# A change to a kernel

A Trainium2 kernel in raw Bass. Each change is traced through the code before it is run; then its result is given, and at the end why.

## The inputs

From the reference program:

~~~python
kernel_name = 'mk_vit_tower_d1_tok_img256_r4_03af98'
~~~

The reference program's inputs, by name, type and shape:

~~~text
x: float32 [4, 1, 1024, 64]
L0_tok_d_gamma_batched: float32 [1024, 1024]
L0_tok_Wq: float32 [64, 64]
L0_tok_bq: float32 [64]
L0_tok_Wk: float32 [64, 64]
L0_tok_bk: float32 [64]
L0_tok_Wv: float32 [64, 64]
L0_tok_bv: float32 [64]
L0_tok_Wo: float32 [64, 64]
L0_tok_bo: float32 [64]
L0_tok_prelu_a: float32 []
L0_attn_qkv_w: float32 [64, 192]
L0_attn_qkv_b: float32 [192]
L0_attn_proj_w: float32 [64, 64]
L0_attn_proj_b: float32 [64]
L0_attn_rpb_table: float32 [127, 8]
L0_ffn_gamma: float32 [64]
L0_ffn_beta: float32 [64]
L0_ffn_Wr: float32 [64, 8]
L0_ffn_br: float32 [8]
L0_ffn_W1: float32 [8, 64, 128]
L0_ffn_b1: float32 [8, 128]
L0_ffn_W2: float32 [8, 128, 64]
L0_ffn_b2: float32 [8, 64]
~~~

## The kernel

This version passes the check below. Parts that the changes do not touch are left out, as marked.

~~~python
import numpy as np
import concourse.bass as bass
from concourse import mybir
from contextlib import ExitStack
def vit_tower_kernel(nc, x_t, gamma_t, tok_pack, aug_pack, wide_pack, b2_rows, rpb_rev, out):
    fp32 = mybir.dt.float32
    bf16 = mybir.dt.bfloat16
    ALU = mybir.AluOpType
    ACT = mybir.ActivationFunctionType
    AX = mybir.AxisListType.X
    P = 128
    D, N_ALL = x_t.shape
    T = gamma_t.shape[0]
    B = N_ALL // T
    NT = T // P
    HALF = T // 2
    NH, RPB = rpb_rev.shape
    DH = D // NH
    G = B * NH
    PARTS = 3
    E = b2_rows.shape[0] // PARTS
    HID = wide_pack.shape[0]
    MAXROW = 96
    RING = 4
    VC = 32
    FW = 2 * P
    CH = 512
    NCH = N_ALL // CH
    KX = 96
    EPS = 1e-5
    SCALE = float(DH) ** -0.5
    LOWEST = -3.0e38
    RT = N_ALL // P // 2
    ds = bass.ds
    qk_scratch = nc.dram_tensor("qk_parts", [G, 2, PARTS, DH, T], bf16).ap()
    v_scratch = nc.dram_tensor("v_padded", [G, P, NT * VC], fp32).ap()
    f_scratch = nc.dram_tensor("bias_parts", [G, PARTS, FW], bf16).ap()
    out_v = out.rearrange("(n p) d -> p n d", p=P)
    ctx = ExitStack()
    with ctx:
        def sb(name, shape, dt):
            return ctx.enter_context(nc.sbuf_tensor(name, shape, dt))
        def sem(name):
            return ctx.enter_context(nc.semaphore(name))
# ... lines 45 to 47 left out
        A = D + 1
# ... lines 49 to 61 left out
        proj2 = sb("proj2", [P, P], fp32)
        wr_pad = sb("wr_pad", [D + 1, VC], fp32)
# ... lines 64 to 73 left out
        ident_b = sb("ident_b", [P, P], bf16)
# ... lines 75 to 78 left out
        ones_done = sb("ones_done", [P, 1], fp32)
        inv_d = sb("inv_d", [P, NT], fp32)
        eps_s = sb("eps_s", [P, NT], fp32)
        zeros = sb("zeros", [P, NT], fp32)
        half_pow = sb("half_pow", [P, NT], fp32)
        qk_scale = sb("qk_scale", [P, 1], fp32)
        g_t = sb("g_t", [KX, 2, T], fp32)
# ... lines 86 to 97 left out
        var = sb("var", [P, 2, NT], fp32)
        varm = sb("varm", [P, 2, NT], fp32)
        vare = sb("vare", [P, 2, NT], fp32)
        rstd = sb("rstd", [P, 2, NT], fp32)
        shrink = sb("shrink", [P, 2, 4, NT], fp32)
        vv_t = sb("vv_t", [P, HALF], fp32)
        hn_t = sb("hn_t", [D + 1, T], fp32)
        qk_h = sb("qk_h", [P, T], bf16)
# ... lines 106 to 124 left out
        lg = sb("lg", [P, B * NT, E], fp32)
# ... lines 126 to 136 left out
        w_top2 = sb("w_top2", [P, B * NT], fp32)
        w_full = sb("w_full", [P, B * NT, E], fp32)
        w_rest = sb("w_rest", [P, B * NT, E], fp32)
        w_p = sb("w_p", [P, B * NT, PARTS, E], bf16)
        xn_all = gamma_sb[0:D + 1, 0:N_ALL // T, :].rearrange("p b t -> p (b t)")
        wt_all = gamma_sb[:, NT // 2:NT // 2 + N_ALL // (2 * T), :].rearrange("p b t -> p (b t)").bitcast(bf16)
        hid = probs[:, 0:2, :]
# ... lines 144 to 146 left out
        ps = ctx.enter_context(nc.psum_tensor("ps", [P, 8, 512], fp32))
# ... lines 148 to 183 left out
        vare_ready = sem("vare_ready")
        rstd_ready = sem("rstd_ready")
# ... lines 186 to 221 left out
        xn_turned = sem("xn_turned")
        xn_ready = sem("xn_ready")
# ... lines 224 to 226 left out
        lg_read = sem("lg_read")
        gap_ready = sem("gap_ready")
        e_gap_ready = sem("e_gap_ready")
        w_split = sem("w_split")
        w_turned = sem("w_turned")
        w_t_copied = sem("w_t_copied")
# ... lines 233 to 239 left out
        out_ready = sem("out_ready")
        route_seq = sem("route_seq")
        res_seq = sem("res_seq")
        rec_ready = sem("rec_ready")
        norm_seq = sem("norm_seq")
        y_seq = sem("y_seq")
        shrink_seq = sem("shrink_seq")
        out_stored = [sem(f"out_stored{i}") for i in range(2)]
        N_OPERANDS = PARTS + 2
        S1A, S2A, PVB, MISC = 0, 4, 6, 7
        max_ps = ps[:, MISC, :].bitcast(bf16)[0:PARTS * NT, 4 * P:5 * P]
        FIRST_SCORES = {0: 1, 3: 2, 5: 1, 7: 1, 9: 1, 11: 1, 13: 2, 15: 7}
        FIRST_MAXIMA = {0: 1, 5: 1, 8: 2, 10: 4, 14: 1, 15: 7}
# ... lines 253 to 290 left out
            def send_max_rows(n, u):
                sp.wait_ge(max_copied, n + 1)
                sp.dma_start(q_ring[MAXROW:MAXROW + PARTS, u, :], max_t[:, :]).then_inc(max_rows[u], 16)
            for b in range(B):
                def store_parts(i, parts):
                    for qk in range(2):
                        sp.dma_start(qk_scratch[NH * b:NH * (b + 1), qk, i, :, :],
                                     parts[D * qk:D * qk + D, :]).then_inc(qk_stored[i], 16)
# ... lines 299 to 320 left out
            def attend_sp(it, first, last):
                for u in range(RING):
                    if not (last and u == RING - 1):
                        send_max_rows(it * RING + (u + 1), (u + 1) % RING)
                    if not (first and u == 0) and not (last and u > 0):
                        sp.wait_ge(o_copied[(u - 1) % RING], it + (2 if u else 1))
                        load_head(it * RING + (u - 1 + RING), (u - 1) % RING)
# ... lines 328 to 339 left out
        def _(pool):
            seq = [0]
            def after(ins):
                seq[0] += 1
                ins.then_inc(pool_seq, 1)
                pool.wait_ge(pool_seq, seq[0])
            gp = nc.gpsimd
            def ones_where(m, base, pattern, mult):
                return gp.affine_select(out=m, in_=m, compare_op=ALU.not_equal, fill=1.0, base=base,
                                        pattern=pattern, channel_multiplier=mult)
# ... lines 350 to 353 left out
                after(gp.memset(m, value))
            after(gp.memset(v_pad[:, :, :, :], 0.0))
            after(gp.memset(v_pad[:, :, :, DH:DH + 1], 1.0))
            for m, value in ((hn_t[D:D + 1, :], 1.0), (proj2[:, :], 0.0), (wr_pad[:, :], 0.0)):
                after(gp.memset(m, value))
            gp.memset(flip_b[:, :], 0.0).then_inc(pads_ready, 1)
            pool.wait_ge(pads_ready, 1)
            for m in (ident_b[:, :], pair_sum[:, :], pick[:, :, :]):
                after(gp.memset(m, 0.0))
# ... lines 363 to 366 left out
            for i in range(PARTS):
                after(ones_where(pick[:, :, :], -E * i, [[-1, E], [0, HID]], 1))
            gp.memset(ones_done[:, :], 0.0).then_inc(consts_ready, 1)
            pool.wait_ge(tables_ready, 1)
            def power(n):
                par = n % 2
                pool.wait_ge(var_ready, n + 1)
                gp.tensor_tensor(varm[:, par, :], var[:, par, :], inv_d[:, :], ALU.mult).then_inc(vare_ready, 1)
                pool.wait_ge(vare_ready, n * 2 + 1)
                gp.tensor_tensor(vare[:, par, :], varm[:, par, :], eps_s[:, :], ALU.add).then_inc(vare_ready, 1)
                pool.wait_ge(vare_ready, n * 2 + 2)
                return gp.tensor_tensor(rstd[:, par, :], vare[:, par, :], half_pow[:, :], ALU.pow)
            for b in range(B):
                power(b).then_inc(rstd_ready, 1)
            def split_maxima(g2):
                for v in range(2):
                    g = g2 * 2 + v
                    pool.wait_ge(s1_reduced[0], g * (NT // 2) + NT // 2)
                    pool.wait_ge(s1_reduced[1], g * (NT // 2) + NT // 2)
                    pool.wait_ge(max_turned[v], g2 + 1)
                    k = g * 3
                    def step(n, ins):
                        ins.then_inc(max_seq, 1)
                        pool.wait_ge(max_seq, k + n)
                    p0, p1, p2 = (max_p[:, v, i, :] for i in range(PARTS))
                    step(1, gp.tensor_tensor(p0, nmax[:, v, :], zeros[:, :], ALU.add))
                    step(2, gp.tensor_tensor(max_rest[:, v, :], nmax[:, v, :], p0, ALU.subtract))
                    step(3, gp.tensor_tensor(p1, max_rest[:, v, :], zeros[:, :], ALU.add))
                    gp.tensor_tensor(p2, max_rest[:, v, :], p1, ALU.subtract).then_inc(max_split, 1)
            split_maxima(0)
            pool.wait_ge(h_ready, B)
            gp.memset(wt_all, 0.0).then_inc(wt_cleared, 1)
            pool.wait_ge(wt_cleared, 1)
            gp.memset(xn_all[D:D + 1, :], 1.0).then_inc(wt_cleared, 1)
            pool.wait_ge(wt_cleared, 2)
            with pool.Fori(1, G // 2) as g2:
                split_maxima(g2)
            for b in range(B):
                n, par = B + b, (B + b) % 2
                step = [5 * b]
                def then(ins):
                    step[0] += 1
                    ins.then_inc(shrink_seq, 1)
                    pool.wait_ge(shrink_seq, step[0])
                then(power(n))
                w = shrink[:, par]
                then(gp.tensor_tensor(w[:, 0, :], rstd[:, par, :], rstd[:, par, :], ALU.mult))
                then(gp.tensor_tensor(w[:, 1, :], w[:, 0, :], varm[:, par, :], ALU.mult))
                then(gp.tensor_tensor(w[:, 2, :], w[:, 1, :], eps_s[:, :], ALU.add))
                then(gp.tensor_tensor(w[:, 3, :], w[:, 2, :], half_pow[:, :], ALU.pow))
                gp.tensor_tensor(rstd[:, par, :], rstd[:, par, :], w[:, 3, :], ALU.mult).then_inc(rstd_ready, 1)
        @block.scalar
        def _(act):
            A = nc.scalar
            def square(n):
                act.wait_ge(xc_ready, n + 1)
                act.wait_ge(var_ready, n)
                A.activation(sq[:, :, :], xc[:, n % 2, :, :], ACT.Square).then_inc(sq_ready, 1)
            def flat(a, b, rows=P):
                return ps[0:rows, a:b, :].rearrange("p a n -> p (a n)")
            def leave_g(b):
                act.wait_ge(g_projected, b + 1)
                if b >= 2:
                    act.wait_ge(tok_scored, (b - 1) * 2 * NT)
                A.activation(g_t[:, b % 2, :], flat(4, 6, KX), ACT.Copy).then_inc(g_copied, 1)
                act.wait_ge(vt_projected, b + 1)
                act.wait_ge(v_turned, b)
                A.activation(vt_s[:, :], ps[:, 6, :], ACT.Copy).then_inc(vt_copied, 1)
            def leave_v(b):
                act.wait_ge(v_turned, b + 1)
                if b >= 2:
                    act.wait_ge(tok_summed, (b - 1) * 2 * NT)
                A.activation(v_s[:, b % 2, :, :].rearrange("p (j c) d -> p c j d", j=2),
                             ps[:, 7, :].rearrange("p (c j d) -> p c j d", j=2, d=D),
                             ACT.Copy).then_inc(v_copied, 1)
# ... lines 442 to 447 left out
            def max_rows_copy(turned, par, sent, sent_slot):
                act.wait_ge(max_turned[par], turned + 1)
                if sent is not None:
                    act.wait_ge(max_rows[sent_slot], sent)
                A.activation(max_t[:, :], max_ps, ACT.Copy).then_inc(max_copied, 1)
# ... lines 453 to 492 left out
            def output_copy(g, u):
                act.wait_ge(pv_done[3], g * (NT // 4) + 1)
                act.wait_ge(o_turned, g - 1)
                A.activation(o_t[:, :], ps[:, PVB, 0:2 * P], ACT.Copy).then_inc(o_copied[(u - 1) % RING], 1)
# ... lines 497 to 515 left out
            def logits_copy(h):
                act.wait_ge(routed, 2 * h + 2)
                act.wait_ge(lg_turned, h)
                A.activation(lg_t[:, :], ps[:, 7 if h else 4, :], ACT.Copy).then_inc(lg_t_copied, 1)
            def xn_copy(b):
                act.wait_ge(xn_turned, b + 1)
                for j in range(2):
                    rows = slice(D * j, D * (j + 1))
                    last = A.activation(xn_all[0:D, T * b + HALF * j:T * b + HALF * (j + 1)], ps[rows, 1, :],
                                        ACT.Identity, scale=gam_c[0:D, :], bias=bet_c[0:D, :])
                last.then_inc(xn_ready, 1)
            def exp_gap(h):
                act.wait_ge(gap_ready, h + 1)
                A.activation(e_gap[:, RT * h:RT * (h + 1)], gap[:, RT * h:RT * (h + 1)], ACT.Exp
                             ).then_inc(e_gap_ready, 1)
            def weights_copy(b):
                act.wait_ge(w_turned, b + 1)
                A.activation(wt_all[0:PARTS * E, T * b:T * (b + 1)],
                             ps[:, 4 + b if b < 2 else 7, :].bitcast(bf16)[0:PARTS * E, 0:T],
                             ACT.Copy).then_inc(w_t_copied, 1)
            act.wait_ge(wt_cleared, 2)
            logits_copy(0)
# ... lines 538 to 541 left out
            xn_copy(B - 2)
            square(2 * B - 1)
            exp_gap(0)
            xn_copy(B - 1)
            for b in range(2):
                weights_copy(b)
            def leave_ye(n):
                for k in (2, 3):
                    act.wait_ge(down_done[k], n * 2 + 2)
                act.wait_ge(ffn_done, n)
                A.activation(ye_t[:, :], ps[:, 6, :], ACT.Copy).then_inc(ye_copied, 1)
            def experts_act(c2, first):
                for i in range(2):
                    n = c2 * 2 + i
                    for e2 in range(E // 2):
                        act.wait_ge(up_done, n * (E // 2) + (e2 + 1))
                        if not (first and i == 0 and e2 < 2):
                            act.wait_ge(hid_scaled[(2 * e2 - 3) % 4], n * 2 + e2 // 2)
                        A.activation(hid[:, e2 % 2, :], flat(2 * (e2 % 2), 2 * (e2 % 2) + 2),
                                     ACT.Gelu).then_inc(hid_ready[e2 % 2], 1)
                        if e2 == 0 and not (first and i == 0):
                            leave_ye(n - 1)
                        if first and i == 0 and e2 == 0:
                            logits_copy(1)
                        if first and i == 0 and e2 == 2:
                            exp_gap(1)
                        if first and i == 1 and e2 < 2:
                            weights_copy(2 + e2)
            experts_act(0, True)
            with act.Fori(1, NCH // 2) as c2:
                experts_act(c2, False)
            leave_ye(NCH - 1)
        @block.vector
        def _(dve):
            V = nc.vector
            def chain(counter, base):
                count = [0]
                def step(ins):
                    count[0] += 1
                    ins.then_inc(counter, 1)
                    dve.wait_ge(counter, base + count[0])
                return step
            V.memset(wqk[:, :], 0.0)
            V.memset(wvo[:, :], 0.0).then_inc(w_cleared, 1)
            V.memset(x_all[D:KX, 0:T], 1.0).then_inc(x_ones, 1)
            for m, value in ((half_pow, -0.5), (inv_d, 1.0 / D), (eps_s, EPS), (zeros, 0.0)):
                V.memset(m[:, :], value)
            V.memset(qk_scale[0:D, :], SCALE)
            V.memset(qk_scale[D:P, :], 1.0).then_inc(tables_ready, 1)
# ... lines 591 to 613 left out
            def over_d(m):
                return m.rearrange("p (m o) -> p m o", o=1).to_broadcast([P, NT, D])
            def norm_center(src, n):
                par = n % 2
                step = chain(norm_seq, 2 * n)
                step(V.tensor_reduce(mean[:, par, :], src, AX, ALU.add))
                step(V.tensor_scalar(nmean[:, par, :], mean[:, par, :], -1.0 / D, None, ALU.mult))
                V.tensor_tensor(xc[:, par, :, :], src, over_d(nmean[:, par, :]), ALU.add).then_inc(xc_ready, 1)
            def norm_var(n):
                dve.wait_ge(sq_ready, n + 1)
                V.tensor_reduce(var[:, n % 2, :], sq[:, :, :], AX, ALU.add).then_inc(var_ready, 1)
            def norm_scale(n):
                dve.wait_ge(rstd_ready, n + 1)
                dve.wait_ge(xc_ready, n + 1)
                if n >= B:
                    V.tensor_tensor(hn[:, n % 2, :, :].rearrange("p (c j) d -> p j c d", j=2),
                                    xc[:, n % 2, :, :].rearrange("p (j c) d -> p j c d", j=2),
                                    rstd[:, n % 2, :].rearrange("p (j c o) -> p j c o", j=2, o=1
                                                                ).to_broadcast([P, 2, NT // 2, D]),
                                    ALU.mult).then_inc(hn_ready, 1)
                    return
                V.tensor_tensor(hn[:, n % 2, :, :], xc[:, n % 2, :, :], over_d(rstd[:, n % 2, :]),
                                ALU.mult).then_inc(hn_ready, 1)
            def row_max(g, s, par):
                dve.wait_ge(s1_ready, g * NT + (s + 1))
                bank = S1A + 2 * (s % 2)
                V.tensor_reduce(nmax[:, par, s:s + 1], ps[:, bank:bank + 2, :].rearrange("p a n -> p (a n)"),
                                AX, ALU.max, negate=True).then_inc(s1_reduced[s % 2], 1)
# ... lines 642 to 693 left out
            def normalize(n):
                dve.wait_ge(o_turned, n + 1)
                o_v = ps[:, MISC, 0:2 * P].rearrange("p (c j x) -> p c j x", c=2, x=VC)
                rec_v = o_rec[:, :].rearrange("p (c j o) -> p c j o", c=2, o=1)
                V.reciprocal(rec_v, o_v[:, :, :, DH:DH + 1]).then_inc(rec_ready, 1)
                dve.wait_ge(rec_ready, n + 1)
                V.tensor_tensor(attn[:, :, ds(n * DH, DH)].rearrange("p (j c) d -> p c j d", c=2),
                                o_v[:, :, :, 0:DH], rec_v.to_broadcast([P, 2, NT // 2, DH]),
                                ALU.mult).then_inc(o_normed, 1)
            def attention_copy(b):
                dve.wait_ge(ao_turned, b + 1)
                V.tensor_copy(ao_t[:, :], ps[:, 0, :]).then_inc(ao_t_copied, 1)
            def projection_copy(b):
                dve.wait_ge(proj_done, b + 1)
                V.tensor_scalar(pt_s[:, :], ps[:, 2, :], proj_b, None, ALU.add).then_inc(pt_copied, 1)
            def residual_center(b):
                h_b = h_all[:, NT * b:NT * (b + 1), :]
                dve.wait_ge(pt_turned, b + 1)
                V.tensor_tensor(h_b.rearrange("p (j c) d -> p c j d", j=2), h_b.rearrange("p (j c) d -> p c j d", j=2),
                                ps[:, 3, :].rearrange("p (c j d) -> p c j d", j=2, d=D),
                                ALU.add).then_inc(res_seq, 1)
                dve.wait_ge(res_seq, b + 1)
                norm_center(h_b, B + b)
            def square_var(b):
                par = (B + b) % 2
                dve.wait_ge(xc_ready, B + b + 1)
                V.tensor_tensor(sq[:, :, :], xc[:, par, :, :], xc[:, par, :, :], ALU.mult).then_inc(sq_ready, 1)
                norm_var(B + b)
            def scale_xn(b):
                norm_scale(B + b)
                dve.wait_ge(wt_cleared, 2)
                dve.wait_ge(xn_turned, b + 1)
                for j in range(2):
                    rows = slice(D * j, D * (j + 1))
                    last = V.tensor_scalar(xn_all[0:D, T * b + HALF * j:T * b + HALF * (j + 1)], ps[rows, 1, :],
                                           gam_c[0:D, :], bet_c[0:D, :], ALU.mult, ALU.add)
                last.then_inc(xn_ready, 1)
            WITHIN = {(2, 0): [(attention_copy, 0)], (2, 1): [(projection_copy, 0)], (2, 2): [(residual_center, 0)],
                      (2, 3): [(square_var, 0), (attention_copy, 1)], (2, 5): [(projection_copy, 1)],
                      (2, 6): [(residual_center, 1)], (2, 7): [(square_var, 1)],
                      (3, 0): [(scale_xn, 0)], (3, 1): [(attention_copy, 2)], (3, 2): [(projection_copy, 2)],
                      (3, 3): [(residual_center, 2)], (3, 4): [(square_var, 2)], (3, 6): [(scale_xn, 1)]}
            def attend_dve(it, first, last):
                for u in range(RING):
                    g = it * RING + u
                    for s in range(NT):
                        if not (last and u >= RING - 2):
                            if s == 0:
                                dve.wait_ge(max_split, g + 1)
                            row_max(g + 2, s, u % 2)
                        if s == 5 and not (first and u == 0):
                            normalize(g - 1)
                        for stage, b in WITHIN.get((u, s), []) if last else []:
                            stage(b)
# ... lines 748 to 753 left out
            def tiles(m, h):
                return m[:, RT * h:RT * (h + 1)]
            def tiles_e(m, h):
                return m[:, RT * h:RT * (h + 1), :]
            def over_e(m, h):
                return tiles(m, h).rearrange("p (m o) -> p m o", o=1).to_broadcast([P, RT, E])
            def first_of(logits, top, hot, h):
                step(V.tensor_reduce(tiles(top, h), tiles_e(logits, h), AX, ALU.max))
                step(V.tensor_tensor(tiles_e(eq, h), tiles_e(logits, h), over_e(top, h), ALU.is_equal))
                step(V.tensor_tensor(tiles_e(eq, h), tiles_e(eq, h), tiles_e(rank, h), ALU.mult))
                step(V.tensor_reduce(tiles(rk, h), tiles_e(eq, h), AX, ALU.max))
                step(V.tensor_tensor(tiles_e(hot, h), tiles_e(rank, h), over_e(rk, h), ALU.is_equal))
            def route_first(h):
                dve.wait_ge(lg_turned, h + 1)
                lg_v = ps[:, 7 if h else 5, :].rearrange("p (c t x) -> p c t x", t=4, x=VC)[:, :, :, 0:E]
                step(V.tensor_copy(tiles_e(lg, h).rearrange("p (t c) e -> p c t e", t=4), lg_v))
                first_of(lg, top1, hot1, h)
            def route_second(h):
                step(V.scalar_tensor_tensor(out=tiles_e(lg2, h), in0=tiles_e(hot1, h), scalar=LOWEST,
                                            in1=tiles_e(lg, h), op0=ALU.mult, op1=ALU.add))
                first_of(lg2, top2, hot2, h)
                V.tensor_tensor(tiles(gap, h), tiles(top2, h), tiles(top1, h), ALU.subtract).then_inc(gap_ready, 1)
            def route_weights(h):
                dve.wait_ge(e_gap_ready, h + 1)
                step(V.tensor_scalar(tiles(den, h), tiles(e_gap, h), 1.0, None, ALU.add))
                step(V.reciprocal(tiles(w_top1, h), tiles(den, h)))
                step(V.tensor_tensor(tiles(w_top2, h), tiles(w_top1, h), tiles(e_gap, h), ALU.mult))
                step(V.tensor_tensor(tiles_e(hot1, h), tiles_e(hot1, h), over_e(w_top1, h), ALU.mult))
                step(V.tensor_tensor(tiles_e(hot2, h), tiles_e(hot2, h), over_e(w_top2, h), ALU.mult))
                step(V.tensor_tensor(tiles_e(w_full, h), tiles_e(hot1, h), tiles_e(hot2, h), ALU.add))
            def route_parts(h):
                p0, p1, p2 = (w_p[:, RT * h:RT * (h + 1), i, :] for i in range(PARTS))
                step(V.tensor_copy(p0, tiles_e(w_full, h)))
                step(V.tensor_tensor(tiles_e(w_rest, h), tiles_e(w_full, h), p0, ALU.subtract))
                step(V.tensor_copy(p1, tiles_e(w_rest, h)))
                V.tensor_tensor(p2, tiles_e(w_rest, h), p1, ALU.subtract).then_inc(w_split, 1)
            route_first(0)
            norm_scale(2 * B - 2)
            residual_center(B - 1)
# ... lines 793 to 797 left out
            def residual(n, i, stored):
                dve.wait_ge(ffn_done, n + 1)
                if stored is not None:
                    dve.wait_ge(out_stored[i], stored)
                V.tensor_tensor(out_s[:, i, :, :], ps[:, 7, 0:CH // P * D].rearrange("p (m d) -> p m d", d=D),
                                h_all[:, ds(n * (CH // P), CH // P), :], ALU.add).then_inc(out_ready, 1)
            def experts_dve(c2, first):
                for i in range(2):
                    n = c2 * 2 + i
                    for e in range(E):
                        dve.wait_ge(hid_ready[(e // 2) % 2], n * 2 + (e // 4 + 1))
                        dve.wait_ge(spread_done, n * E + (e + 1))
                        if not (first and i == 0 and e < 4):
                            dve.wait_ge(down_done[e % 4], n * 2 + e // 4)
                        V.tensor_tensor(hid_w[:, e % 4, :], hid[:, (e // 2) % 2, CH * (e % 2):CH * (e % 2 + 1)],
                                        ps[:, 4 + e % 2, :], ALU.mult).then_inc(hid_scaled[e % 4], 1)
                        if first and i == 0 and e in (1, 3, 5, 6):
                            {1: route_first, 3: route_second, 5: route_weights, 6: route_parts}[e](1)
                        if e == 3 and not (first and i == 0):
                            residual(n - 1, 1 - i, None if first else c2 * 16 + (1 if i else -15))
            experts_dve(0, True)
# ... lines 819 to 822 left out
        def _(pe):
            mm = nc.tensor.matmul
            def turn_four(dst_bank, src, done):
                for c in range(NT // 2):
                    last = nc.tensor.transpose(ps[:, dst_bank, P * c:P * (c + 1)], src[:, P * c:P * (c + 1)],
                                               ident[:, :])
                last.then_inc(done, 1)
            def turn(src, bank, done):
                for m in range(NT):
                    c = m % (NT // 2)
                    last = nc.tensor.transpose(ps[0:D, bank + m // (NT // 2), P * c:P * (c + 1)], src(m), ident[:, :])
                last.then_inc(done, 1)
# ... lines 835 to 851 left out
            def turn_v(b):
                pe.wait_ge(vt_copied, b + 1)
                if b >= 2:
                    pe.wait_ge(y_read, b - 1)
                turn_four(7, vt_s, v_turned)
# ... lines 857 to 860 left out
            def score(at):
                b, u = at // (2 * NT), at % (2 * NT)
                s, j = u // 2, u % 2
                if u == 0:
                    pe.wait_ge(g_copied, b + 1)
                if at >= 3:
                    pe.wait_ge(tok_gated, at - 2)
                mm(ps[:, at % 3, :], x_all[:, T * b + P * s:T * b + P * (s + 1)],
                   g_t[:, b % 2, HALF * j:HALF * (j + 1)], start=True, stop=True).then_inc(tok_scored, 1)
            def retain(at):
                b, u = at // (2 * NT), at % (2 * NT)
                s, j = u // 2, u % 2
                if u == 0:
                    pe.wait_ge(v_copied, b + 1)
                    pe.wait_ge(ret_copied, b)
                pe.wait_ge(tok_gated, at + 1)
                mm(ps[D * j:D * (j + 1), 3, :], v_s[:, b % 2, s, :], gated[:, at % 4, :], start=(s == 0),
                   stop=(s == NT - 1)).then_inc(tok_summed, 1)
# ... lines 879 to 889 left out
            def turn_maxima(g, par):
                pe.wait_ge(max_split, g + 1)
                nc.tensor.transpose(max_ps, max_p[:, par, :, :].rearrange("p a m -> p (a m)"),
                                    ident_b[:, :]).then_inc(max_turned[par], 1)
# ... lines 894 to 965 left out
            def values(it, g, m, u):
                if m == 0 and not (isinstance(g, int) and g == 0):
                    pe.wait_ge(o_copied[(u - 1) % RING], it + (2 if u else 1))
                for j in range(2):
                    pe.wait_ge(exp_done[j], g * NT + (m + 2))
                for j in range(4):
                    last = mm(ps[VC * j:VC * (j + 1), PVB, 0:2 * P], v_ring[:, u, m, :],
                              probs[:, m % 4, 2 * P * j:2 * P * (j + 1)], start=(m == 0), stop=(m == NT - 1))
                last.then_inc(pv_done[m % 4], 1)
            def turn_output(before, copied, maxima):
                pe.wait_ge(o_copied[before], copied)
                pe.wait_ge(max_copied, maxima)
                for c in range(2):
                    last = nc.tensor.transpose(ps[:, MISC, P * c:P * (c + 1)], o_t[:, P * c:P * (c + 1)], ident[:, :])
                last.then_inc(o_turned, 1)
            def turn_attention(b):
# ... lines 982 to 988 left out
                last.then_inc(ao_turned, 1)
            def project_attention(b):
                pe.wait_ge(ao_t_copied, b + 1)
                mm(ps[:, 2, :], proj2[:, :], ao_t[:, :], start=True, stop=True).then_inc(proj_done, 1)
            def turn_projection(b):
                pe.wait_ge(pt_copied, b + 1)
                pe.wait_ge(res_seq, b)
                turn_four(3, pt_s, pt_turned)
            def turn_norm(b):
                pe.wait_ge(hn_ready, B + b + 1)
                pe.wait_ge(xn_ready, b)
                for c in range(NT // 2):
                    last = nc.tensor.transpose(ps[:, 1, P * c:P * (c + 1)],
                                               hn[:, b % 2, 2 * c:2 * c + 2, :].rearrange("p m d -> p (m d)"),
                                               ident[:, :])
                last.then_inc(xn_turned, 1)
            def logits(b):
                pe.wait_ge(xn_ready, b + 1)
                for j in range(2):
                    t = 2 * (b % 2) + j
                    last = mm(ps[VC * t:VC * (t + 1), 7 if b >= 2 else 4, :], wr_pad[:, :],
                              xn_all[:, T * b + HALF * j:T * b + HALF * (j + 1)], start=True, stop=True)
                last.then_inc(routed, 1)
            def turn_logits(h):
                pe.wait_ge(lg_t_copied, h + 1)
                turn_four(7 if h else 5, lg_t, lg_turned)
            def turn_weights(b):
                pe.wait_ge(w_split, b // 2 + 1)
                if b == 3:
                    pe.wait_ge(w_t_copied, 3)
                for m in range(NT):
                    last = nc.tensor.transpose(
                        ps[:, 4 + b if b < 2 else 7, :].bitcast(bf16)[0:PARTS * E, P * m:P * (m + 1)],
                        w_p[:, NT * b + m, :, :].rearrange("p a e -> p (a e)"), ident_b[:, :])
                last.then_inc(w_turned, 1)
            WITHIN = {(2, 0): [(turn_attention, 0)], (2, 1): [(project_attention, 0)], (2, 3): [(turn_projection, 0)],
                      (2, 4): [(turn_attention, 1)], (2, 5): [(project_attention, 1)],
                      (2, 7): [(turn_projection, 1)], (3, 1): [(turn_norm, 0)], (3, 2): [(turn_attention, 2)],
                      (3, 3): [(project_attention, 2)], (3, 5): [(turn_projection, 2)], (3, 7): [(turn_norm, 1)]}
            def attend_pe(it, first, last):
                for u in range(RING):
                    g = it * RING + u
                    ahead = not (last and u >= RING - 2)
                    start, end = first and u == 0, last and u == RING - 1
                    pe.wait_ge(max_rows[u], it * 16 + 16)
                    pe.wait_ge(values_loaded[u], it * 16 + 16)
                    if ahead:
                        pe.wait_ge(operands[(u + 2) % RING],
                                   (it + (u + 2) // RING) * (16 * N_OPERANDS) + 16 * N_OPERANDS)
                    for s in range(NT):
                        scores_by_key(g, s, u)
                        if s == 1 and not start:
                            values(it, g - 1, NT - 1, (u - 1) % RING)
                        if ahead:
                            scores_by_query(g + 2, s, (u + 2) % RING)
                        if s == 0 and not start:
                            values(it, g - 1, NT - 2, (u - 1) % RING)
                        if s > 1:
                            values(it, g, s - 2, u)
                        if s == 1 and not end:
                            if not (first and u < 2):
                                pe.wait_ge(o_normed, g - 1)
                            turn_maxima(g + 1, (u + 1) % 2)
                        if s == 4 and end:
                            pe.wait_ge(o_normed, g - 1)
                        if s == 4 and not start:
                            turn_output((u - 1) % RING, it + (2 if u else 1), G if end else g + 2)
                        for stage, b in WITHIN.get((u, s), []) if last else []:
                            stage(b)
# ... lines 1058 to 1073 left out
            project_attention(B - 1)
            turn_norm(B - 2)
            turn_projection(B - 1)
            turn_norm(B - 1)
            for b in range(2):
                turn_weights(b)
            pe.wait_ge(w_t_copied, 2)
            pe.wait_ge(xn_ready, B)
            def down(n, e):
                pe.wait_ge(hid_scaled[e % 4], n * 2 + (e // 4 + 1))
                mm(ps[D * (e % 2):D * (e % 2 + 1), 6, :], w2_s[:, e, :], hid_w[:, e % 4, :],
                   start=(e < 2), stop=(e >= E - 2)).then_inc(down_done[e % 4], 1)
            def finish(n, first):
                if not first:
                    pe.wait_ge(out_ready, n)
                pe.wait_ge(ye_copied, n + 1)
                for t in range(CH // P):
                    y_out = ps[:, 7, D * t:D * (t + 1)]
                    for k in range(PARTS):
                        mm(y_out, wt_all[:, ds(n * CH + t * P, P)], b2_p[:, k, :], start=(k == 0), stop=False)
                    last = mm(y_out, ye_t[:, P * t:P * (t + 1)], pair_sum[:, :], start=False, stop=True)
                last.then_inc(ffn_done, 1)
            def experts_pe(c2, first):
                for i in range(2):
                    n = c2 * 2 + i
                    start = first and i == 0
                    for e2 in range(E // 2):
                        if not (start and e2 < 2):
                            pe.wait_ge(hid_ready[e2 % 2], n * 2 + e2 // 2)
                        for k in range(2):
                            last = mm(ps[:, 2 * (e2 % 2) + k, :], w1_a[:, 2 * e2 + k, :], xn_all[:, ds(n * CH, CH)],
                                      start=True, stop=True)
                        last.then_inc(up_done, 1)
                        for e in (2 * e2, 2 * e2 + 1):
                            if not (start and e < 2):
                                pe.wait_ge(hid_scaled[(e - 2) % 4], n * 2 + (e + 2) // 4)
                            mm(ps[:, 4 + e % 2, :], pick[:, e, :], wt_all[:, ds(n * CH, CH)], start=True,
                               stop=True).then_inc(spread_done, 1)
                        for k in range(2):
                            if e2:
                                if e2 == 1 and k == 0 and not start:
                                    pe.wait_ge(ye_copied, n)
                                down(n, 2 * e2 - 2 + k)
                            elif not start:
                                down(n - 1, E - 2 + k)
                        if start and e2 == 0:
                            for b in range(2, B):
                                logits(b)
                        if start and e2 == 1:
                            turn_logits(1)
                        if first and i == 1 and e2 < 2:
                            turn_weights(2 + e2)
                        if e2 == 1 and not start:
                            if first:
                                pe.wait_ge(w_t_copied, B)
                            finish(n - 1, first and i == 1)
            experts_pe(0, True)
            with pe.Fori(1, NCH // 2) as c2:
                experts_pe(c2, False)
            for k in range(2):
                down(NCH - 1, E - 2 + k)
            finish(NCH - 1, False)
def kernel(**inputs):
# ... lines 1137 to 1143 left out
    def aug(w, bias):
        return np.concatenate([w, bias.reshape(1, -1)], axis=0)
    def twice(w):
        return np.concatenate([w.reshape(w.shape[0], -1)] * 2, axis=0)
# ... lines 1148 to 1166 left out
    for name, v in arrays.items():
        v = np.ascontiguousarray(v)
        feeds[name] = v
        args.append(nc.dram_tensor(name, v.shape, mybir.dt.from_np(v.dtype), kind="ExternalInput").ap())
    out = nc.dram_tensor("out", (x.size // x.shape[-1], x.shape[-1]), mybir.dt.float32, kind="ExternalOutput").ap()
# ... lines 1172 to 1175 left out
~~~

## The check

Each version is built for the chip and then run in the instruction-level simulator with its race detector on. The run must end, and the outputs must be finite and agree with the reference within bounds. A version can fail by a data race, a semaphore race, a deadlock, NaN or inf, wrong values, a read of memory that it has not written, or a refusal by the build. The simulator fills memory that was never written with NaN and refuses most reads of bytes that still belong to an earlier tile.

## Change 1, to the kernel above

~~~diff
--- before.py
+++ after.py
@@ -79,6 +79,8 @@
         ones_done = sb("ones_done", [P, 1], fp32)
         inv_d = sb("inv_d", [P, NT], fp32)
         eps_s = sb("eps_s", [P, NT], fp32)
+        inv_d2 = sb("inv_d2", [P, NT], fp32)
+        eps2_s = sb("eps2_s", [P, NT], fp32)
         zeros = sb("zeros", [P, NT], fp32)
         half_pow = sb("half_pow", [P, NT], fp32)
         qk_scale = sb("qk_scale", [P, 1], fp32)
@@ -99,7 +101,6 @@
         varm = sb("varm", [P, 2, NT], fp32)
         vare = sb("vare", [P, 2, NT], fp32)
         rstd = sb("rstd", [P, 2, NT], fp32)
-        shrink = sb("shrink", [P, 2, 4, NT], fp32)
         vv_t = sb("vv_t", [P, HALF], fp32)
         hn_t = sb("hn_t", [D + 1, T], fp32)
         qk_h = sb("qk_h", [P, T], bf16)
@@ -137,7 +138,7 @@
         w_top2 = sb("w_top2", [P, B * NT], fp32)
         w_full = sb("w_full", [P, B * NT, E], fp32)
         w_rest = sb("w_rest", [P, B * NT, E], fp32)
-        w_p = sb("w_p", [P, B * NT, PARTS, E], bf16)
+        w_p = sb("w_p", [P, 2, NT, 2, VC], bf16)
         xn_all = gamma_sb[0:D + 1, 0:N_ALL // T, :].rearrange("p b t -> p (b t)")
         wt_all = gamma_sb[:, NT // 2:NT // 2 + N_ALL // (2 * T), :].rearrange("p b t -> p (b t)").bitcast(bf16)
         hid = probs[:, 0:2, :]
@@ -243,7 +244,6 @@
         rec_ready = sem("rec_ready")
         norm_seq = sem("norm_seq")
         y_seq = sem("y_seq")
-        shrink_seq = sem("shrink_seq")
         out_stored = [sem(f"out_stored{i}") for i in range(2)]
         N_OPERANDS = PARTS + 2
         S1A, S2A, PVB, MISC = 0, 4, 6, 7
@@ -354,7 +354,8 @@
                 after(gp.memset(m, value))
             after(gp.memset(v_pad[:, :, :, :], 0.0))
             after(gp.memset(v_pad[:, :, :, DH:DH + 1], 1.0))
-            for m, value in ((hn_t[D:D + 1, :], 1.0), (proj2[:, :], 0.0), (wr_pad[:, :], 0.0)):
+            for m, value in ((hn_t[D:D + 1, :], 1.0), (proj2[:, :], 0.0), (wr_pad[:, :], 0.0),
+                             (w_p[:, :, :, :, :], 0.0)):
                 after(gp.memset(m, value))
             gp.memset(flip_b[:, :], 0.0).then_inc(pads_ready, 1)
             pool.wait_ge(pads_ready, 1)
@@ -370,10 +371,11 @@
             pool.wait_ge(tables_ready, 1)
             def power(n):
                 par = n % 2
+                over, add = (inv_d, eps_s) if n < B else (inv_d2, eps2_s)
                 pool.wait_ge(var_ready, n + 1)
-                gp.tensor_tensor(varm[:, par, :], var[:, par, :], inv_d[:, :], ALU.mult).then_inc(vare_ready, 1)
+                gp.tensor_tensor(varm[:, par, :], var[:, par, :], over[:, :], ALU.mult).then_inc(vare_ready, 1)
                 pool.wait_ge(vare_ready, n * 2 + 1)
-                gp.tensor_tensor(vare[:, par, :], varm[:, par, :], eps_s[:, :], ALU.add).then_inc(vare_ready, 1)
+                gp.tensor_tensor(vare[:, par, :], varm[:, par, :], add[:, :], ALU.add).then_inc(vare_ready, 1)
                 pool.wait_ge(vare_ready, n * 2 + 2)
                 return gp.tensor_tensor(rstd[:, par, :], vare[:, par, :], half_pow[:, :], ALU.pow)
             for b in range(B):
@@ -402,19 +404,7 @@
             with pool.Fori(1, G // 2) as g2:
                 split_maxima(g2)
             for b in range(B):
-                n, par = B + b, (B + b) % 2
-                step = [5 * b]
-                def then(ins):
-                    step[0] += 1
-                    ins.then_inc(shrink_seq, 1)
-                    pool.wait_ge(shrink_seq, step[0])
-                then(power(n))
-                w = shrink[:, par]
-                then(gp.tensor_tensor(w[:, 0, :], rstd[:, par, :], rstd[:, par, :], ALU.mult))
-                then(gp.tensor_tensor(w[:, 1, :], w[:, 0, :], varm[:, par, :], ALU.mult))
-                then(gp.tensor_tensor(w[:, 2, :], w[:, 1, :], eps_s[:, :], ALU.add))
-                then(gp.tensor_tensor(w[:, 3, :], w[:, 2, :], half_pow[:, :], ALU.pow))
-                gp.tensor_tensor(rstd[:, par, :], rstd[:, par, :], w[:, 3, :], ALU.mult).then_inc(rstd_ready, 1)
+                power(B + b).then_inc(rstd_ready, 1)
         @block.scalar
         def _(act):
             A = nc.scalar
@@ -521,7 +511,7 @@
                 act.wait_ge(xn_turned, b + 1)
                 for j in range(2):
                     rows = slice(D * j, D * (j + 1))
-                    last = A.activation(xn_all[0:D, T * b + HALF * j:T * b + HALF * (j + 1)], ps[rows, 1, :],
+                    last = A.activation(xn_all[0:D, T * b + HALF * j:T * b + HALF * (j + 1)], ps[rows, 7 if b == B - 1 else 1, :],
                                         ACT.Identity, scale=gam_c[0:D, :], bias=bet_c[0:D, :])
                 last.then_inc(xn_ready, 1)
             def exp_gap(h):
@@ -529,9 +519,10 @@
                 A.activation(e_gap[:, RT * h:RT * (h + 1)], gap[:, RT * h:RT * (h + 1)], ACT.Exp
                              ).then_inc(e_gap_ready, 1)
             def weights_copy(b):
-                act.wait_ge(w_turned, b + 1)
+                h, k = b // 2, b % 2
+                act.wait_ge(w_turned, h + 1)
                 A.activation(wt_all[0:PARTS * E, T * b:T * (b + 1)],
-                             ps[:, 4 + b if b < 2 else 7, :].bitcast(bf16)[0:PARTS * E, 0:T],
+                             ps[:, 7 if h else 4, :].bitcast(bf16)[VC * k:VC * k + PARTS * E, 0:T],
                              ACT.Copy).then_inc(w_t_copied, 1)
             act.wait_ge(wt_cleared, 2)
             logits_copy(0)
@@ -542,7 +533,6 @@
             xn_copy(B - 2)
             square(2 * B - 1)
             exp_gap(0)
-            xn_copy(B - 1)
             for b in range(2):
                 weights_copy(b)
             def leave_ye(n):
@@ -562,11 +552,14 @@
                         if e2 == 0 and not (first and i == 0):
                             leave_ye(n - 1)
                         if first and i == 0 and e2 == 0:
+                            xn_copy(B - 1)
+                        if first and i == 0 and e2 == 1:
                             logits_copy(1)
-                        if first and i == 0 and e2 == 2:
+                        if first and i == 1 and e2 == 0:
                             exp_gap(1)
-                        if first and i == 1 and e2 < 2:
-                            weights_copy(2 + e2)
+                if first:
+                    for b in range(2, B):
+                        weights_copy(b)
             experts_act(0, True)
             with act.Fori(1, NCH // 2) as c2:
                 experts_act(c2, False)
@@ -584,7 +577,8 @@
             V.memset(wqk[:, :], 0.0)
             V.memset(wvo[:, :], 0.0).then_inc(w_cleared, 1)
             V.memset(x_all[D:KX, 0:T], 1.0).then_inc(x_ones, 1)
-            for m, value in ((half_pow, -0.5), (inv_d, 1.0 / D), (eps_s, EPS), (zeros, 0.0)):
+            for m, value in ((half_pow, -0.5), (inv_d, 1.0 / D), (eps_s, EPS), (inv_d2, (1.0 + EPS) / D),
+                             (eps2_s, EPS * EPS), (zeros, 0.0)):
                 V.memset(m[:, :], value)
             V.memset(qk_scale[0:D, :], SCALE)
             V.memset(qk_scale[D:P, :], 1.0).then_inc(tables_ready, 1)
@@ -719,8 +713,9 @@
                 dve.wait_ge(xc_ready, B + b + 1)
                 V.tensor_tensor(sq[:, :, :], xc[:, par, :, :], xc[:, par, :, :], ALU.mult).then_inc(sq_ready, 1)
                 norm_var(B + b)
-            def scale_xn(b):
+            def scale(b):
                 norm_scale(B + b)
+            def xn_affine(b):
                 dve.wait_ge(wt_cleared, 2)
                 dve.wait_ge(xn_turned, b + 1)
                 for j in range(2):
@@ -728,11 +723,11 @@
                     last = V.tensor_scalar(xn_all[0:D, T * b + HALF * j:T * b + HALF * (j + 1)], ps[rows, 1, :],
                                            gam_c[0:D, :], bet_c[0:D, :], ALU.mult, ALU.add)
                 last.then_inc(xn_ready, 1)
-            WITHIN = {(2, 0): [(attention_copy, 0)], (2, 1): [(projection_copy, 0)], (2, 2): [(residual_center, 0)],
-                      (2, 3): [(square_var, 0), (attention_copy, 1)], (2, 5): [(projection_copy, 1)],
-                      (2, 6): [(residual_center, 1)], (2, 7): [(square_var, 1)],
-                      (3, 0): [(scale_xn, 0)], (3, 1): [(attention_copy, 2)], (3, 2): [(projection_copy, 2)],
-                      (3, 3): [(residual_center, 2)], (3, 4): [(square_var, 2)], (3, 6): [(scale_xn, 1)]}
+            WITHIN = {(2, 0): [(attention_copy, 0)], (2, 1): [(projection_copy, 0)], (2, 3): [(residual_center, 0)],
+                      (2, 4): [(attention_copy, 1), (square_var, 0)], (2, 6): [(projection_copy, 1)],
+                      (3, 0): [(residual_center, 1)], (3, 1): [(scale, 0), (square_var, 1)],
+                      (3, 3): [(xn_affine, 0), (attention_copy, 2)], (3, 5): [(projection_copy, 2)],
+                      (3, 6): [(scale, 1)], (3, 7): [(residual_center, 2), (xn_affine, 1), (square_var, 2)]}
             def attend_dve(it, first, last):
                 for u in range(RING):
                     g = it * RING + u
@@ -766,7 +761,8 @@
             def route_first(h):
                 dve.wait_ge(lg_turned, h + 1)
                 lg_v = ps[:, 7 if h else 5, :].rearrange("p (c t x) -> p c t x", t=4, x=VC)[:, :, :, 0:E]
-                step(V.tensor_copy(tiles_e(lg, h).rearrange("p (t c) e -> p c t e", t=4), lg_v))
+                V.tensor_copy(tiles_e(lg, h).rearrange("p (t c) e -> p c t e", t=4), lg_v).then_inc(lg_read, 1)
+                dve.wait_ge(lg_read, h + 1)
                 first_of(lg, top1, hot1, h)
             def route_second(h):
                 step(V.scalar_tensor_tensor(out=tiles_e(lg2, h), in0=tiles_e(hot1, h), scalar=LOWEST,
@@ -782,11 +778,12 @@
                 step(V.tensor_tensor(tiles_e(hot2, h), tiles_e(hot2, h), over_e(w_top2, h), ALU.mult))
                 step(V.tensor_tensor(tiles_e(w_full, h), tiles_e(hot1, h), tiles_e(hot2, h), ALU.add))
             def route_parts(h):
-                p0, p1, p2 = (w_p[:, RT * h:RT * (h + 1), i, :] for i in range(PARTS))
-                step(V.tensor_copy(p0, tiles_e(w_full, h)))
-                step(V.tensor_tensor(tiles_e(w_rest, h), tiles_e(w_full, h), p0, ALU.subtract))
-                step(V.tensor_copy(p1, tiles_e(w_rest, h)))
-                V.tensor_tensor(p2, tiles_e(w_rest, h), p1, ALU.subtract).then_inc(w_split, 1)
+                p0, p1, p2 = (w_p[:, h, :, :, E * i:E * (i + 1)].rearrange("p m k e -> p k m e") for i in range(PARTS))
+                full, rest = (tiles_e(m, h).rearrange("p (k m) e -> p k m e", k=2) for m in (w_full, w_rest))
+                step(V.tensor_copy(p0, full))
+                step(V.tensor_tensor(rest, full, p0, ALU.subtract))
+                step(V.tensor_copy(p1, rest))
+                V.tensor_tensor(p2, rest, p1, ALU.subtract).then_inc(w_split, 1)
             route_first(0)
             norm_scale(2 * B - 2)
             residual_center(B - 1)
@@ -801,6 +798,7 @@
                     dve.wait_ge(out_stored[i], stored)
                 V.tensor_tensor(out_s[:, i, :, :], ps[:, 7, 0:CH // P * D].rearrange("p (m d) -> p m d", d=D),
                                 h_all[:, ds(n * (CH // P), CH // P), :], ALU.add).then_inc(out_ready, 1)
+            ROUTE = {(0, 5): route_first, (0, 7): route_second, (1, 1): route_weights, (1, 2): route_parts}
             def experts_dve(c2, first):
                 for i in range(2):
                     n = c2 * 2 + i
@@ -811,8 +809,8 @@
                             dve.wait_ge(down_done[e % 4], n * 2 + e // 4)
                         V.tensor_tensor(hid_w[:, e % 4, :], hid[:, (e // 2) % 2, CH * (e % 2):CH * (e % 2 + 1)],
                                         ps[:, 4 + e % 2, :], ALU.mult).then_inc(hid_scaled[e % 4], 1)
-                        if first and i == 0 and e in (1, 3, 5, 6):
-                            {1: route_first, 3: route_second, 5: route_weights, 6: route_parts}[e](1)
+                        if first and (i, e) in ROUTE:
+                            ROUTE[i, e](1)
                         if e == 3 and not (first and i == 0):
                             residual(n - 1, 1 - i, None if first else c2 * 16 + (1 if i else -15))
             experts_dve(0, True)
@@ -998,7 +996,7 @@
                 pe.wait_ge(hn_ready, B + b + 1)
                 pe.wait_ge(xn_ready, b)
                 for c in range(NT // 2):
-                    last = nc.tensor.transpose(ps[:, 1, P * c:P * (c + 1)],
+                    last = nc.tensor.transpose(ps[:, 7 if b == B - 1 else 1, P * c:P * (c + 1)],
                                                hn[:, b % 2, 2 * c:2 * c + 2, :].rearrange("p m d -> p (m d)"),
                                                ident[:, :])
                 last.then_inc(xn_turned, 1)
@@ -1012,19 +1010,17 @@
             def turn_logits(h):
                 pe.wait_ge(lg_t_copied, h + 1)
                 turn_four(7 if h else 5, lg_t, lg_turned)
-            def turn_weights(b):
-                pe.wait_ge(w_split, b // 2 + 1)
-                if b == 3:
-                    pe.wait_ge(w_t_copied, 3)
+            def turn_weights(h):
+                pe.wait_ge(w_split, h + 1)
                 for m in range(NT):
                     last = nc.tensor.transpose(
-                        ps[:, 4 + b if b < 2 else 7, :].bitcast(bf16)[0:PARTS * E, P * m:P * (m + 1)],
-                        w_p[:, NT * b + m, :, :].rearrange("p a e -> p (a e)"), ident_b[:, :])
+                        ps[:, 7 if h else 4, :].bitcast(bf16)[0:2 * VC, P * m:P * (m + 1)],
+                        w_p[:, h, m, :, :].rearrange("p k x -> p (k x)"), ident_b[:, :])
                 last.then_inc(w_turned, 1)
             WITHIN = {(2, 0): [(turn_attention, 0)], (2, 1): [(project_attention, 0)], (2, 3): [(turn_projection, 0)],
-                      (2, 4): [(turn_attention, 1)], (2, 5): [(project_attention, 1)],
-                      (2, 7): [(turn_projection, 1)], (3, 1): [(turn_norm, 0)], (3, 2): [(turn_attention, 2)],
-                      (3, 3): [(project_attention, 2)], (3, 5): [(turn_projection, 2)], (3, 7): [(turn_norm, 1)]}
+                      (2, 4): [(turn_attention, 1)], (2, 6): [(project_attention, 1)],
+                      (3, 0): [(turn_projection, 1)], (3, 2): [(turn_norm, 0)], (3, 3): [(turn_attention, 2)],
+                      (3, 5): [(project_attention, 2)], (3, 7): [(turn_projection, 2), (turn_norm, 1)]}
             def attend_pe(it, first, last):
                 for u in range(RING):
                     g = it * RING + u
@@ -1074,11 +1070,10 @@
             project_attention(B - 1)
             turn_norm(B - 2)
             turn_projection(B - 1)
-            turn_norm(B - 1)
-            for b in range(2):
-                turn_weights(b)
+            turn_weights(0)
             pe.wait_ge(w_t_copied, 2)
-            pe.wait_ge(xn_ready, B)
+            pe.wait_ge(res_seq, B)
+            pe.wait_ge(xn_ready, B - 1)
             def down(n, e):
                 pe.wait_ge(hid_scaled[e % 4], n * 2 + (e // 4 + 1))
                 mm(ps[D * (e % 2):D * (e % 2 + 1), 6, :], w2_s[:, e, :], hid_w[:, e % 4, :],
@@ -1117,17 +1112,21 @@
                             elif not start:
                                 down(n - 1, E - 2 + k)
                         if start and e2 == 0:
+                            turn_norm(B - 1)
+                        if start and e2 == 1:
                             for b in range(2, B):
                                 logits(b)
-                        if start and e2 == 1:
+                        if start and e2 == 2:
                             turn_logits(1)
-                        if first and i == 1 and e2 < 2:
-                            turn_weights(2 + e2)
                         if e2 == 1 and not start:
                             if first:
-                                pe.wait_ge(w_t_copied, B)
+                                pe.wait_ge(lg_read, 2)
                             finish(n - 1, first and i == 1)
+                        if first and i == 1 and e2 == 3:
+                            pe.wait_ge(out_ready, 1)
+                            turn_weights(1)
             experts_pe(0, True)
+            pe.wait_ge(w_t_copied, B)
             with pe.Fori(1, NCH // 2) as c2:
                 experts_pe(c2, False)
             for k in range(2):
~~~

### Trace

1. Hunks in order.
- Adds `inv_d2`, `eps2_s`; removes `shrink`; `w_p` becomes `[P, 2, NT, 2, VC]` bf16; `shrink_seq` goes.
- Pool: memset of `w_p`; `power` picks constants by `n < B`; the five shrink steps go.
- ACT: `xn_copy` reads bank 7 for b = 3; `weights_copy` reads bank 4 or 7 at rows `VC*k`; `xn_copy(B-1)`, `logits_copy(1)`, `exp_gap(1)` and `weights_copy(2, 3)` move later.
- DVE: two new memsets; `scale_xn` is split; `WITHIN` is redrawn; `route_first` increments `lg_read`; `route_parts` takes the new layout; the h = 1 routing moves.
- PE: `turn_norm(3)` targets bank 7; `turn_weights(h)` does two batches at once; `WITHIN` is redrawn; waits change before the experts; `turn_norm(3)`, `logits(2, 3)`, `turn_logits(1)` and `turn_weights(1)` move.
The code fits B = 4, D = 64, T = 1024, NT = 8, E = 8, RT = 16; these are used below.

2. Space: `shrink` frees 256 B, the constants add 64 B, and `w_p` goes from 1536 to 2048 B. Growth is 320 B per partition and the total cannot be formed from printed lines.

3. Norm arithmetic. The old result is [(v+eps)·(v/(v+eps)+eps)]^-0.5 = [v(1+eps)+eps²]^-0.5. The new constants `(1.0 + EPS) / D` and `EPS * EPS` give the same. Both memsets precede the one carrying `tables_ready`, on which the pool waits. `vare_ready` counts stay 2 per n and `rstd_ready` stays 1 per n.
Could `power(6)` overwrite `vare[0]` or `rstd[0]` early? It waits `var_ready` 7, raised by `square_var(2)` at (3,7), after `scale(0)` at (3,1) waited for `rstd_ready` 5. Closed by that wait and DVE's strict FIFO queue.

4. `w_p`. `p0` is `[P, 2, 8, 8]` after rearrange, and `full` splits 16 tiles as k·8 + m, the same shape, with three free dims. Pads x = 24..31 are zeroed by the pool memset, which `after` completes before `pads_ready`; DVE writes far later, behind `rstd_ready`, and PE reads behind `w_split`. The transpose turns `[128, 64]` into `[64, 128]`, and eight of them fill 1024 bf16 columns, exactly one bank. ACT reads rows 0:24 and 32:56, matching k = 0 and 1. The new operands check out in shape and in order.

5. `WITHIN`, by hand. PE `turn_projection(0)` at (2,3) needs `pt_copied` 1 (DVE (2,1)); DVE `residual_center(0)` at (2,3) needs `pt_turned` 1. PE `project_attention(1)` at (2,6) needs `ao_t_copied` 2 (DVE (2,4)). PE `turn_projection(1)` at (3,0) needs `pt_copied` 2 (DVE (2,6)) and `res_seq` 1. DVE `scale(0)` at (3,1) needs the pool after `square_var(0)`. PE `turn_norm(0)` at (3,2) feeds `xn_affine(0)` at (3,3). At (3,7) PE does `turn_projection(2)` then `turn_norm(1)`; DVE does `residual_center(2)`, then `xn_affine(1)`. `turn_norm(1)` needs `hn_ready` 6 (DVE (3,6)) and `xn_ready` 1 (DVE (3,3)). No cycle appears. `pt_s` is rewritten by `projection_copy(1)` only after `residual_center(0)` saw `pt_turned` 1. `turn_attention` is partly left out, so its own waits are not judged.

6. Entry to the experts. `turn_weights(0)` fills bank 4, and PE waits `w_t_copied` 2. `res_seq` 4 frees bank 3; `xn_ready` 3 frees bank 1 after `xn_copy(2)`; bank 5 was read by `route_first(0)`, which precedes `w_split` 1. Banks 0 to 5 are therefore ordered for n = 0.

7. First expert trip, n = 0.
- PE e2 = 0: up into banks 0, 1; spread e = 0, 1; then `turn_norm(3)` writes all 128 rows of bank 7 and raises `xn_turned` to 4.
- ACT e2 = 0: Gelu raises `hid_ready[0]` to 1; then `xn_copy(3)` waits `xn_turned` 4 and reads `ps[0:64, 7, :]`, next `ps[64:128, 7, :]`. Only the second read carries `xn_ready` (to 4).
- PE e2 = 1: up into banks 2, 3 with no wait; spread e = 2, 3 wait `hid_scaled[0] >= 1` and `hid_scaled[1] >= 1`; `down(0, 0)` and `down(0, 1)` wait on the same values; then `logits(2)`.

8. Question: is `logits(2)` held until `xn_copy(3)` has read bank 7? `logits` has `pe.wait_ge(xn_ready, b + 1)`, so b = 2 waits for 3. That was already met before the experts by `pe.wait_ge(xn_ready, B - 1)`. It then writes `ps[VC * t:VC * (t + 1), 7, :]` for t = 0, 1, which is rows 0:64 of bank 7, precisely what the first half of `xn_copy(3)` reads.
Is there an indirect order? `hid_scaled[0]` and `hid_scaled[1]` come from DVE e = 0 and 1, which wait `hid_ready[0] >= 1` and `spread_done`. That `hid_ready[0]` is raised by the Gelu before `xn_copy(3)` in ACT's queue. `hid_ready[1]`, which does follow `xn_copy(3)`, is needed first by DVE e = 2, and nothing before `logits(2)` on PE depends on e = 2. `hn_ready` and `xn_turned` lie upstream of the read. No chain leads from the read to the write.
Before the change the normed tile sat in bank 1 and `xn_ready` 4 was awaited before the experts; both protections went. `logits(3)` waits for 4 and is safe, but it comes after `logits(2)`. The Trainium skill's PSUM page says a TensorE write and a ScalarE read in one bank and quadrant may collide, and that engines synchronise only through semaphores.

9. Is it only a theoretical overlap? After the Gelu, DVE does two 512-wide multiplies before `hid_scaled[1]`, while ACT does the first half read. The first read may often finish in time, so the values could come out right; the accesses are unordered all the same.

10. Remaining places. `logits_copy(1)` waits `routed` 4; `turn_logits(1)` waits `lg_t_copied` 2; `route_first(1)` at (0,5) raises `lg_read` to 2, which guards `finish(0)`. `turn_weights(1)` waits `out_ready` 1, raised by `residual(0)` at n = 1, e = 3, and `w_split` 2, from (1,2). The later `finish(1)` follows `w_t_copied` 4. No cycle is seen: `exp_gap(1)` needs `gap_ready` 2 from (0,7), before `route_weights(1)` at (1,1). Whether a left-out line also touches `lg_read` is not visible.

11. Weighing: arithmetic, layout and the attention schedule hold. One fault is found: PE's `logits(2)` write into bank 7, rows 0:64, against ACT's `xn_copy(3)` read of the same bytes, with only the already satisfied `xn_ready >= 3` between them. The forecast is a data race report on PSUM bank 7.

Verdict before the run: it fails with a data race (chance of passing: 8 in 100).

### Result

The version failed with a data race.

~~~text
PsumBankConflict: PSUM bank conflict (core 0): PE WRITE(ps) and the earlier Activation READ(ps) both use PSUM bank 7, partitions 0-31, and nothing orders them: the earlier instruction is Activation instruction #633 and engine PE is only synchronized with Activation instructions through #632.
Prior Instruction I-1482 : ACT Activation wait:S[xn_turned]>=4 out=[dt.float32@gamma_sb_set+3072:[[8192, 64], [1, 512]]] in=[dt.float32@ps_set+3584:[[4096, 64], [1, 512]], dt.float32@wide_w_set+643:[[644, 64], [1, 1]], dt.float32@wide_w_set+642:[[644, 64], [1, 1]], 0] func=ActivationFunctionType.Identity 
Current Instruction I-4879 :  PE Matmult wait:S[xn_ready]>=3 out=[dt.float32@ps_set+3584:[[4096, 32], [1, 512]]] in=[dt.float32@gamma_sb_set+2048:[[8192, 65], [1, 512]], dt.float32@wr_pad_set:[[32, 65], [1, 32]]] start_tensor_calc=True stop_tensor_calc=True tile_size=(128, 32) tile_position=(0, 0) 
~~~

## Trying a fix

Step 8 already found this fault. Activation #633 is the first half of `xn_copy(3)`, waiting for `xn_turned` 4; PE I-4879 is `logits(2)` on bank 7, waiting only for `xn_ready` 3. PE is synchronized through #632. PE needs `xn_ready` 4 before either logits write, now awaited only by `logits(3)`.

~~~diff
--- before.py
+++ after.py
@@ -1115,4 +1115,5 @@
                             turn_norm(B - 1)
                         if start and e2 == 1:
+                            pe.wait_ge(xn_ready, B)
                             for b in range(2, B):
                                 logits(b)
~~~

The increment to `xn_ready` 4 is on the second half read, after the first in ACT order, so both bank 7 reads precede `logits(2)`. ACT's copy needs only the earlier `turn_norm(3)` and the first `up_done`, so the wait closes no printed cycle. No space or increment count changes. Later bank 7 uses are ordered by `lg_t_copied`, `lg_read`, `out_ready` and `w_t_copied`. The main remaining risk is a hidden fault around left-out lines. Chance of passing: 88 in 100.

The patched version passed the check.

The pass confirms that awaiting `xn_ready` 4 cures the reported race and that no fault was hidden behind it in the simulator; the patched version was not run on a chip. It gives up the overlap of `logits(2)` with `xn_copy(3)` and nothing else of the change. The forecast's "needs only" is too narrow: ACT's queue also puts earlier instructions first, such as `weights_copy`, which waits for `w_turned` 1.

## Why change 1 failed

A wait that covers a write's input data need not cover the old contents of its destination. `logits(b)` takes its count from its own input tile, so for b = 2 it is met before the experts. Before the change, `turn_norm(3)` used bank 1 and PE waited for `xn_ready` B before the experts. The Trainium skill's PSUM page says that colliding accesses to one bank and quadrant raise an error and that colliding reads mostly return wrong data, so a chip is exposed too (not run).

The trace in hindsight. The forecast before the run was right. Step 8 decided it: it asked which `xn_ready` value holds `logits(2)`, found 3 already met, and followed `hid_scaled` and `hid_ready` without finding a chain to the half read.

Step 8's line that engines synchronise only through semaphores stands on the skill's architecture page, not on its PSUM page.

Step 5 leaves `turn_attention` unjudged and step 10 leaves unseen uses of `lg_read` open. The patched version passed with one wait added, so neither hid a fault that the check finds. Step 9's remark that values "could come out right" is timing reasoning, not run.

To carry over. When a tile moves to another PSUM bank, or its reader moves later, recheck what orders the next writers of that bank after the reader: a threshold that was enough for its input data may not cover the read of the old contents.
